# A change to a kernel

A Trainium2 kernel in raw Bass for eight cores. Each change is traced through the code before it is run; then its result is given, and at the end why.

## The inputs

From the reference program:

~~~python
kernel_name = 'mk_seq_postln_d1_jaxref_2048_860b9f'
def setup_inputs(seed: int = 0):
    np.random.seed(seed)
    _w = jnp.asarray
    def _L0_attn_setup():
        import jax, jax.numpy as jnp
        import numpy as np
        D_INNER = 2048
        D_STATE = 16
        DT_RANK = 128
        BATCH = 2
        SEQLEN = 2048
        key = jax.random.key(seed)
        ks = jax.random.split(key, 5)
        x = jax.random.normal(ks[0], (BATCH, SEQLEN, D_INNER), dtype=jnp.float32)
        x_proj_w = jax.random.normal(ks[1], (DT_RANK + 2 * D_STATE, D_INNER), dtype=jnp.float32) * (1.0 / np.sqrt(D_INNER))
        dt_proj_w = jax.random.normal(ks[2], (D_INNER, DT_RANK), dtype=jnp.float32) * (1.0 / np.sqrt(DT_RANK))
        dt_proj_b = jax.random.normal(ks[3], (D_INNER,), dtype=jnp.float32) * 0.1
        a_init = jnp.broadcast_to(jnp.arange(1, D_STATE + 1, dtype=jnp.float32)[None, :], (D_INNER, D_STATE))
        A_log = jnp.log(a_init)
        D_param = jnp.ones((D_INNER,), dtype=jnp.float32)
        return {'x': x, 'x_proj_w': x_proj_w, 'dt_proj_w': dt_proj_w, 'dt_proj_b': dt_proj_b, 'A_log': A_log, 'D_param': D_param}
    _L0_attn_in = _L0_attn_setup()
    def _L0_ffn_setup():
        import jax, jax.numpy as jnp
        import numpy as np
        EPS = 1e-07
        CURVATURE = 1.0
        MAX_NORM_RATIO = 0.99
        B, L, N, K = (4, 2048, 2048, 2048)
        def _ternary_init(key, n, k):
            rand = jax.random.normal(key, (n, k), dtype=jnp.float32)
            threshold = 0.5 * jnp.mean(jnp.abs(rand))
            return jnp.where(rand > threshold, 1.0, jnp.where(rand < -threshold, -1.0, 0.0)).astype(jnp.float32)
        key = jax.random.key(seed)
        kx, kw = jax.random.split(key)
        x = jax.random.normal(kx, (B, L, N), dtype=jnp.float32)
        weight = _ternary_init(kw, N, K)
        scale = jnp.full((K,), 1.0 / np.sqrt(N), dtype=jnp.float32)
        return {'x': x, 'weight': weight, 'scale': scale}
    _L0_ffn_in = _L0_ffn_setup()
    _d = {
        "L0_attn_x": _L0_attn_in["x"],
        "L0_attn_x_proj_w": _L0_attn_in["x_proj_w"],
        "L0_attn_dt_proj_w": _L0_attn_in["dt_proj_w"],
        "L0_attn_dt_proj_b": _L0_attn_in["dt_proj_b"],
        "L0_attn_A_log": _L0_attn_in["A_log"],
        "L0_attn_D_param": _L0_attn_in["D_param"],
        "L0_ffn_weight": _L0_ffn_in["weight"],
        "L0_ffn_scale": _L0_ffn_in["scale"],
    }
    _x0 = _d["L0_attn_x"]
    _d["L0_attn_x"] = jax.random.normal(jax.random.fold_in(jax.random.key(seed), 1), (8, 2048, 2048), dtype=_x0.dtype)
    del _x0
    return _d
~~~

## The kernel

This version passes the check below. Parts that the changes do not touch are left out, as marked.

~~~python
import numpy as np
import ml_dtypes
import concourse.bass as bass
import concourse.mybir as mybir
from concourse.bass_utils import run_bass_kernel_spmd
from contextlib import ExitStack
F32 = mybir.dt.float32
BF16 = mybir.dt.bfloat16
AF = mybir.ActivationFunctionType
ALU = mybir.AluOpType
L = 2048
DM = 2048
NST = 16
TL = 512
NCH = L // TL
NDT = DM // 128
NKT = 16
NTB = TL // 128
NP = NST // 2
# ... lines 20 to 26 stand in the diff
RD = 1.0 / DM
SEMS = (
    "const_in", "xpw_in", "dtw_in", "wc0", "wc1", "xq0", "xq1", "xq2",
    "xq3", "bct_in",
    "bc_scr", "ut0", "ut1", "ut2", "rt_in", "et0", "et1", "w0", "w1",
    "out_st", "memsets",
    "crep0", "crep2", "crep4", "crep6", "crep7", "ht0", "ht1", "ht2",
# ... lines 34 to 45 stand in the diff
NTP = len(TP)
LAST = NCH - 1
S_MEAN = 10
# ... lines 49 to 62 stand in the diff
S_XQ = (20, 30, 44, 74)
S_CAST = 4
# ... lines 65 to 70 left out
NR = 26
NG = 5
# ... lines 73 to 96 stand in the diff
    n = st - S_FFN
    return min(max(2 * n, 0, 4 + FFN_STEP * (n - 2)), NKT * (NDT + 1))
def kt_done(kt):
    return next(st for st in range(STEPS) if ffn_at(st) >= 17 * (kt + 1))
def partial_tiles():
    tiles = []
    for kt in range(NKT):
        st = P_FFN + sum(tiles) // P_STEP
        tiles.append(min((st - 16) // NP + 1, NDT - 2))
    return tiles
PART = partial_tiles()
def part_at(st):
# ... lines 109 to 114 stand in the diff
    return ("u_h", j + 1) if j < 2 else ("u", j - 1)
def gth(k):
    j, p = divmod(k, NP)
    return j * len(GP) + GP.index(p) + 1
class K:
    def build(s):
# ... lines 121 to 133 left out
        s.out_d = dr("out", [L, DM], F32, kind="ExternalOutput").ap()
        s.wbf_d = dr("wbf", [NKT, 128, NDT, 128], BF16, kind="Internal").ap()
        s.bcscr_d = dr("bcscr", [NP, 2 * TL], BF16, kind="Internal").ap()
        with ExitStack() as ctx:
            def sb(name, shape, dt):
                return ctx.enter_context(nc.sbuf_tensor(name, shape, dt))
# ... lines 140 to 146 left out
            s.c_scl = sb("c_scl", [128, NKT], F32)
            s.eye_b = sb("eye_b", [128, 128], BF16)
            s.avg_b = sb("avg_b", [128, 128], BF16)
            s.sel_b = sb("sel_b", [128, 1], BF16)
            s.cw_scl = sb("cw_scl", [128, 1], F32)
# ... lines 152 to 158 stand in the diff
            s.x_b = sb("x_b", [128, 24, TL], BF16)
            s.du_b = sb("du_b", [128, TL], BF16)
            s.bc32 = sb("bc32", [32, TL], BF16)
# ... lines 162 to 166 left out
            s.C_rep = sb("C_rep", [128, len(GP), 2, TL], BF16)
# ... lines 168 to 173 left out
            s.rT = sb("rT", [128, NTB, DM], BF16)
            s.w_sl = sb("w_sl", [128, 2, NDT, 128], BF16)
            s.e_k = sb("e_k", [128, 2, TL], BF16)
            s.eT = sb("eT", [128, NTB, DM], BF16)
            s.r2_b = sb("r2_b", [128, DM], F32)
# ... lines 179 to 181 left out
            s.r2_late = (s.r2_b[:], late_a[:, 0:DM], late_a[:, DM:2 * DM],
                         late_b[:, 0:DM])
            s.junk_late = late_b[:, DM:2 * DM]
            pa = ctx.enter_context(nc.psum_tensor("pa", [128, 2048], F32))
# ... lines 186 to 191 stand in the diff
            s.sem = {nm: ctx.enter_context(nc.semaphore(nm)) for nm in SEMS}
# ... lines 193 to 197 left out
            block.vector(s.vector_program)
# ... lines 199 to 206 stand in the diff
        if kt in (9, 10):
            f = s.c_xpw[:].rearrange("p d r -> p (d r)").bitcast(F32)
            return f[:, (kt - 9) * TL:(kt - 8) * TL]
        if kt in (12, 13):
            f = s.c_dtw[:].bitcast(F32)
            return f[:, (kt - 12) * TL:(kt - 11) * TL]
        q = s.part_x(kt)
        return s.x_b[:, q:q + 2, :].rearrange("p s t -> p (s t)").bitcast(F32)
# ... lines 215 to 217 left out
    def w_rest(s, kt):
        if kt % 4 >= 2:
            return s.w_sl[:, kt % 2, :, :]
# ... lines 221 to 233 stand in the diff
        for out, in_ in ((s.c_dtb, s.dtb_d), (s.c_A, s.alog_d),
                         (s.c_dp, s.dp_d), (s.c_scl, s.scl_d),
# ... lines 236 to 238 left out
        s.sync_ut(e, 0)
# ... lines 240 to 246 stand in the diff
                s.load_w(e, c * NKT + st - 2)
# ... lines 248 to 270 left out
            if 0 < c < NCH:
                s.sync_tokens(e, c - 1, st)
# ... lines 273 to 289 stand in the diff
        if off == 0 and 0 <= i < NDT:
            s.sync_rt(e, c, i)
        for kt in range(NKT):
            if st == kt_done(kt):
                n = c * NKT + kt
                e.wait_ge(S["e_ev"], n + 1)
                if kt == 0 and c > 0:
                    e.wait_ge(S["sq"], c * NTB)
                e.dma_start_transpose(
                    out=s.eT[:, :, kt * 128:(kt + 1) * 128],
                    in_=s.e_k[:, n % 2, :]
# ... lines 301 to 323 stand in the diff
        k = j * NP + TP[w]
        e.wait_ge(S["scan"], k + 1)
# ... lines 326 to 332 left out
        S = s.sem
# ... lines 334 to 346 left out
        S = s.sem
# ... lines 348 to 356 left out
        S = s.sem
# ... lines 358 to 363 left out
    def sync_rt(s, e, c, i):
        S = s.sem
        e.wait_ge(S["r_ev"], c * NDT + i + 1)
        if i == 0 and c > 0:
            e.wait_ge(S["r2"], c * NTB)
        e.dma_start_transpose(
            out=s.rT[:, :, i * 128:(i + 1) * 128],
            in_=s.r_b[:, (c * NDT + i) % NR, :]).then_inc(S["rt_in"], 16)
    def load_w(s, e, g):
        S = s.sem
# ... lines 374 to 385 left out
    def load_w_rest(s, e, kt):
        S = s.sem
        n = PART[kt]
        if kt < 2:
            e.wait_ge(S["ffn_mm"], NCH * NKT)
            e.wait_ge(S["rt_in"], LAST * NDT * 16)
        elif kt < 4:
            e.wait_ge(S["part_mm"], NKT - 3 + kt)
        else:
# ... lines 395 to 401 stand in the diff
        for q in range(4):
# ... lines 403 to 408 left out
        for k in range(NK):
# ... lines 410 to 426 left out
            if c + 1 < NCH and st >= STEPS - NP:
                s.diag_b(e, c + 1, st - (STEPS - NP), S["diag"])
# ... lines 429 to 442 stand in the diff
            e.wait_ge(S["d_mm"], (c * 4 + q - 6) * 4 + 4)
# ... lines 444 to 449 left out
        S = s.sem
# ... lines 451 to 459 left out
        S = s.sem
# ... lines 461 to 469 left out
        S = s.sem
        c, st = divmod(k, STEPS)
# ... lines 472 to 482 left out
        S = s.sem
# ... lines 484 to 492 left out
    def diag_c(s, e, c, w):
        S = s.sem
# ... lines 495 to 497 left out
        e.tensor_tensor(
            s.diagC[:, w, :, :, :],
            s.eye_b[:].unsqueeze(1).unsqueeze(2).broadcast_to(
# ... lines 501 to 508 stand in the diff
            e.wait_ge(row, n_row(c, name))
        if st == S_VAR:
            e.wait_ge(S["mrow_ev"], c + 1)
            tt(t("m2"), t("mean"), t("mean"), ALU.mult).then_inc(row, 1)
            e.wait_ge(S["srr"], (c + 1) * NTB)
            ts(t("srd"), t("srr"), RD, None, ALU.mult).then_inc(row, 1)
            after("srd")
            tt(t("var"), t("srd"), t("m2"), ALU.subtract).then_inc(row, 1)
            after("var")
# ... lines 518 to 535 stand in the diff
            ts(t("a"), t("v"), EPS_F, None, ALU.add).then_inc(row, 1)
# ... lines 537 to 556 stand in the diff
        e.wait_ge(row, n_row(c, "nm", tb))
        tt(t("mm")[:, col], t("nm")[:, col], t("nm")[:, col], ALU.mult
           ).then_inc(row, 1)
        e.wait_ge(row, n_row(c, "mm", tb))
        tt(t("bq")[:, col], t("epse")[:, col], t("mm")[:, col],
           ALU.subtract).then_inc(row, 1)
    def gpsimd_r2(s, e, c, tb):
        S = s.sem
        t = s.t
        row = S["row"]
        col = slice(tb, tb + 1)
# ... lines 568 to 571 left out
        e.tensor_tensor(s.r2_b[:], s.eT[:, tb, :], s.rT[:, tb, :], ALU.add
                        ).then_inc(S["r2"], 1)
        e.tensor_scalar(t("nm0")[:, col], t("r2sum")[:, col], -RD, None,
                        ALU.mult).then_inc(row, 1)
# ... lines 576 to 582 stand in the diff
        col = slice(tb, tb + 1)
        e.wait_ge(S["nmr"], n_a2(LAST - 1, tb))
# ... lines 585 to 606 stand in the diff
        for dt in range(NDT):
# ... lines 608 to 652 left out
        S = s.sem
# ... lines 654 to 665 left out
        S = s.sem
# ... lines 667 to 680 left out
    def tensor_yt(s, e, k):
        S = s.sem
# ... lines 683 to 689 left out
        for tb in range(NTB):
            for n in range(2):
                mm = e.matmul(s.ps_y[:, tb * 128:(tb + 1) * 128],
# ... lines 693 to 697 left out
        S = s.sem
# ... lines 699 to 709 left out
        for tb in range(NTB):
# ... lines 711 to 723 left out
        S = s.sem
# ... lines 725 to 749 left out
    def tensor_ffn(s, e, k, c, st):
        S = s.sem
        if c == 0 and st >= S_SUM and (st - S_SUM) % SUM_GAP == 0:
            g = (st - S_SUM) // SUM_GAP
            if g < NKT:
# ... lines 755 to 757 left out
                for dt in range(NDT):
                    mm = e.matmul(s.ps_f(g)[:, 0:128], s.avg_b[:],
# ... lines 760 to 785 left out
    def mrow_mm(s, e):
        for tb in range(NTB):
            e.matmul(s.ps_m[:, tb:tb + 1],
                     s.mean_b[:, tb * 128:(tb + 1) * 128],
                     s.sel_b[:, 0:1], start=True, stop=True,
                     skip_group_check=True).then_inc(s.sem["mrow_mm"], 1)
    def tensor_part(s, e, st):
        S = s.sem
        for m in range(part_at(st), part_at(st + 1)):
# ... lines 795 to 805 left out
            mm = e.matmul(s.ps_f(kt), s.w_sl[:, g % 2, i, :],
# ... lines 807 to 811 left out
        S = s.sem
# ... lines 813 to 818 left out
    def tensor_rest(s, e):
        S = s.sem
# ... lines 821 to 824 left out
        e.wait_ge(S["mean_ev"], NCH)
# ... lines 826 to 848 stand in the diff
        act = e.activation
        e.wait_ge(S["const_in"], 80)
        act(s.c_A[:], s.c_A[:], AF.Exp).then_inc(S["a_exp"], 1)
# ... lines 852 to 860 left out
        e.wait_ge(S["a_neg"], 1)
# ... lines 862 to 868 stand in the diff
                s.scalar_dae(e, k + 2)
            if p == 1 and j + 2 < NJ:
# ... lines 871 to 887 left out
            if c == 0 and st >= S_SUM + 2 and (st - S_SUM - 2) % SUM_GAP == 0:
                g = (st - S_SUM - 2) // SUM_GAP
                if g < NKT:
                    e.wait_ge(S["ffn_mm"], g + 1)
                    act(s.cw[:, g, :], s.ps_f(g)[:, 0:128], AF.Copy,
                        scale=s.cw_scl[:, 0:1]).then_inc(S["chi_ev"], 1)
            for kt in range(NKT):
                if k == LAST * STEPS + part_done(kt):
                    s.scalar_part(e, kt)
# ... lines 897 to 902 stand in the diff
        if c > 0:
            e.wait_ge(S["bct_in"], c * 16)
            e.wait_ge(S["bc_scr"], c * 16)
        e.activation(s.bc32[:], s.ps_bc, AF.Copy).then_inc(S["bc_ev"], 1)
    def scalar_sp_exp(s, e, j, src):
        S = s.sem
# ... lines 909 to 916 left out
        S = s.sem
# ... lines 918 to 920 left out
    def scalar_dae(s, e, k):
        S = s.sem
# ... lines 923 to 928 left out
        e.activation(s.dae_x[:, k % 3, 0, :], s.delta[:, j % 3, :], AF.Exp,
                     scale=s.c_A[:, n:n + 1])
# ... lines 931 to 934 left out
        S = s.sem
# ... lines 936 to 949 left out
        S = s.sem
# ... lines 951 to 956 left out
    def scalar_r(s, e, j):
        S = s.sem
        e.wait_ge(S["d_mm"], j + 1)
        if j >= NR:
            old = (j - NR) // NDT
            e.wait_ge(S["ffn_mm"], (old + 2) * NKT)
            e.wait_ge(S["rt_in"], (old + 1) * NDT * 16)
        e.activation(s.r_b[:, j % NR, :], s.ps_y, AF.Copy
                     ).then_inc(S["r_ev"], 1)
    def scalar_part(s, e, kt):
        S = s.sem
        e.wait_ge(S["part_mm"], kt + 1)
        if kt < 4:
            e.wait_ge(S["d_mm"], LAST * NDT)
        elif kt in (9, 10):
            e.wait_ge(S["du_mm"], NCH * NDT)
            e.wait_ge(S["bc_mm"], NCH * NDT)
        elif kt in (12, 13):
            e.wait_ge(S["dpre_mm"], NJ)
        elif kt == 15:
            e.wait_ge(S["ut%d" % ((NJ - 2) % 3)], ((NJ - 2) // 3 + 1) * 16)
            e.wait_ge(S["ut%d" % ((NJ - 1) % 3)], ((NJ - 1) // 3 + 1) * 16)
        else:
# ... lines 980 to 985 stand in the diff
        t = s.t
# ... lines 987 to 1005 stand in the diff
                    e.wait_ge(S["et1" if n % 2 else "et0"], n // 2 * 16)
                act(s.e_k[:, n % 2, :], s.ps_f(n), AF.Copy,
                    scale=s.c_scl[:, kt:kt + 1]).then_inc(S["e_ev"], 1)
# ... lines 1009 to 1025 stand in the diff
                    e.wait_ge(S["srr"], (c + 1) * NTB)
                else:
                    e.wait_ge(S["see"], n)
                act(s.r2_b[:], s.eT[:, tb, :], AF.Square,
                    accum_out=t("see")[:, col]).then_inc(S["see"], 1)
        if st == S_VAR + 1:
            after_row("ve")
            act(t("lnve"), t("ve"), AF.Ln).then_inc(S["arow"], 1)
# ... lines 1034 to 1052 stand in the diff
            act(t("ro"), t("lo"), AF.Exp, scale=-1.0).then_inc(S["arow"], 1)
    def scalar_r2(s, e, k):
        S = s.sem
# ... lines 1056 to 1064 stand in the diff
                scale=t("ff")[:, tb:tb + 1],
                accum_out=t("r2sum")[:, tb:tb + 1]).then_inc(S["fe"], 1)
        if r2_at(k, 3):
            s.scalar_r2sq(e, *r2_at(k, 3))
        if r2_at(k, 4):
            c, tb = r2_at(k, 4)
            col = slice(tb, tb + 1)
# ... lines 1072 to 1074 left out
            act(t("lnq")[:, col], t("r2sq")[:, col], AF.Ln, scale=RD,
                bias=t("bq")[:, col]).then_inc(S["lnq"], 1)
            e.wait_ge(S["lnq"], n)
            act(t("rq")[:, col], t("lnq")[:, col], AF.Exp, scale=-0.5
                ).then_inc(S["rq"], 1)
            e.wait_ge(S["rq"], n)
# ... lines 1081 to 1100 stand in the diff
        S = s.sem
        e.memset(s.dae_x[:, :, 1, 0:1], 0.0).then_inc(S["zero_col"], 1)
        e.memset(s.avg_b[:], RD).then_inc(S["memsets"], 1)
# ... lines 1104 to 1116 left out
        for dt in range(NDT):
            e.tensor_scalar(s.c_diag[:, dt, :], s.eye_b[:],
                            s.c_D1[:, dt:dt + 1], None, ALU.mult
                            ).then_inc(S["diag_d"], 1)
        for j in range(2):
# ... lines 1122 to 1131 stand in the diff
                    e.wait_ge(S["chi_ev"], g + 1)
                    e.scalar_tensor_tensor(
                        s.cw[64:65, g, :], s.ps_f(g)[64:65, 0:128],
# ... lines 1135 to 1182 stand in the diff
        j, p = divmod(k, NP)
        if p % 4 == 0 and j > 0:
            e.wait_ge(S["st_ev"], min(j - 1, NJ - NDT - 1) * 2 + p // 4 + 1)
        if k >= NP and p in TP:
            e.wait_ge(S["ht%d" % TP.index(p)], j * 16)
        elif k >= NP:
            e.wait_ge(S["cmul"], gth(k - NP))
        e.wait_ge(S["dae"], k + 1)
        e.wait_ge(S["b_mm"], k + 1)
        if k == 0:
            e.wait_ge(S["zero_col"], 1)
        n = 2 * p
        init = s.state[:, j % NDT, n:n + 1] if c > 0 else 0.0
        e.tensor_tensor_scan(
            s.h[:, p, :, :].rearrange("p n t -> p (n t)"),
            s.dae_x[:, k % 3, :, :].rearrange("p n t -> p (n t)"),
            s.ps_b[:, k % 2, :, :].rearrange("p n t -> p (n t)"),
            init, ALU.mult, ALU.add).then_inc(S["scan"], 1)
# ... lines 1201 to 1236 left out
~~~

## The check

Each version is built for the chip and then run in the instruction-level simulator with its race detector on. The run must end, and the outputs must be finite and agree with the reference within bounds. A version can fail by a data race, a semaphore race, a deadlock, NaN or inf, wrong values, a read of memory that it has not written, or a refusal by the build. The simulator fills memory that was never written with NaN and refuses most reads of bytes that still belong to an earlier tile.

## Change 1, to the kernel above

~~~diff
--- before.py
+++ after.py
@@ -20,7 +20,6 @@
 STEPS = NDT * NP
 NK = NCH * STEPS
 NJ = NCH * NDT
-END = NK + STEPS
 EPS_LN = 1e-5
 EPS_F = 1e-7
 MAXN = 0.99
@@ -34,12 +33,13 @@
     "yt_mm", "bc_mm", "du_mm", "dpre_mm", "b_mm", "y_mm", "d_mm", "mean_mm",
     "mrow_mm", "ffn_mm",
     "a_exp", "d1_add", "d0", "a0", "carry", "zero_col", "bc_ev", "du_ev", "sp_exp", "sp_ln", "dae", "st_ev",
-    "r_ev", "mhi_ev", "mean_ev", "mrow_ev", "chi_ev", "cw_ev", "e_ev", "srr", "see", "see_v",
-    "arow", "fe", "sq", "lnq", "rq",
-    "nmr", "o_ev", "o_ev_v",
-    "a_neg", "diag_d", "diag_h", "diag", "diag_c", "scan", "row", "row_t", "r2", "r2_t",
+    "r_ev", "mhi_ev", "mean_ev", "mrow_ev", "chi_ev", "cw_ev", "e_ev", "srr", "see",
+    "arow", "fe", "sq", "lnq", "rq", "se_mm", "sq_l", "arow_l", "t_a", "t_p",
+    "nmr", "o_ev", "o_ev_v", "cr_l",
+    "a_neg", "diag_d", "diag_h", "diag", "diag_c", "scan", "row", "row_t", "r2",
     "cmul", "u_h", "u",
-    "part_mm", "part_ev", "wr0", "wr1", "wr2", "wr3", "e_ev_v", "o_ev_p",
+    "part_mm", "part_ev", "wr0", "wr1", "wp0", "wp1", "wp2", "wp3",
+    "el0", "el1", "el2", "e_ev_v", "o_ev_p",
 )
 TP = (1, 3, 5)
 GP = (0, 2, 4, 6, 7)
@@ -49,14 +49,14 @@
 S_MROW = 18
 S_FFN = 13
 S_RT = 13
-S_SRR = ((48, 52, 56, 60), (52, 54, 56, 60))
+S_SRR = (48, 52, 56, 60)
 S_VAR = 62
-S_SEE = ((71, 74, 77, 80), (74, 76, 78, 80))
-S_V2 = (82, 83)
-RT_LAST = (119, 119, 120, 120, 121, 121, 123, 123, 125, 125, 127, 127, 128,
+S_SEE = (71, 74, 77, 80)
+S_V2 = 82
+RT_LAST = (120, 121, 121, 123, 123, 125, 125, 127, 127, 127, 127, 127, 128,
            128, 129, 136)
 S_WR = 100
-S_R2 = ((89, 98, 107, 116), (90, 91, 92, 93))
+S_R2 = (89, 98, 107, 116)
 FFN_STEP = 5
 S_BC = 90
 S_DU = 106
@@ -73,24 +73,29 @@
 ROWS = ("m2", "srd", "var", "ve", "epse", "v2r", "v2", "num", "a", "w1", "d",
         "f1", "o", "om", "f2", "ff")
 PER_TB = ("nm0", "nm", "mm", "bq")
-PER_TB_LAST = ("nm", "mm", "bq")
+ROWS_LAST = ("m2", "srd", "var", "ve", "epse", "rs2", "sb", "sums", "v2r",
+             "v2", "num", "a", "d", "rd", "f1", "o", "om", "ro", "f2", "ff",
+             "ffe", "ffs", "mean2", "two", "mm", "q1", "q", "arg", "nmr",
+             "c1")
+AROWS_LAST = ("lv", "v", "w", "lnq", "rq")
+PIECES = ((0, 8), (8, 13), (13, 16))
+NPC = len(PIECES)
 AROWS = ("lnve", "rs2", "lv", "v", "w", "ld", "rd", "lo", "ro")
 def n_row(c, name, tb=None):
-    per = PER_TB if c < LAST else PER_TB_LAST
-    base = c * (len(ROWS) + NTB * len(PER_TB)) if c < LAST else 0
+    base = c * (len(ROWS) + NTB * len(PER_TB))
     if tb is None:
         return base + ROWS.index(name) + 1
-    return base + len(ROWS) + tb * len(per) + per.index(name) + 1
+    return base + len(ROWS) + tb * len(PER_TB) + PER_TB.index(name) + 1
+def n_last(name):
+    return ROWS_LAST.index(name) + 1
 def n_arow(c, name):
     return c * len(AROWS) + AROWS.index(name) + 1
 def n_a2(c, tb):
     return c * NTB + tb + 1
-def r2_step(c, tb):
-    return S_R2[c == LAST][tb]
 def r2_at(k, after):
-    for c in range(NCH):
+    for c in range(LAST):
         for tb in range(NTB):
-            if (c + 1) * STEPS + r2_step(c, tb) + after == k:
+            if (c + 1) * STEPS + S_R2[tb] + after == k:
                 return c, tb
     return None
 def ffn_at(st):
@@ -109,6 +114,10 @@
     return min(max(P_STEP * (st - P_FFN), 0), sum(PART))
 def part_done(kt):
     return P_FFN - (-sum(PART[:kt + 1]) // P_STEP)
+def rest_in(kt):
+    if kt < 2:
+        return "wr%d" % kt, 16
+    return "wp%d" % (kt % 4), (kt + 2) // 4 * 16
 def mean_last(dt):
     return max(107 + dt, NP * dt + 17)
 def tile_u(j):
@@ -152,7 +161,9 @@
             s.state = sb("state", [128, NDT, NST], BF16)
             s.cw = sb("cw", [128, NKT, 128], BF16)
             s.mean_b = sb("mean_b", [128, TL], BF16)
-            s.tok = sb("tok", [128, 37, NTB], F32)
+            s.tok = sb("tok", [128, 44, NTB], F32)
+            s.acc = sb("acc", [128, 2, NTB, NPC], F32)
+            s.sums = sb("sums", [128, 2, NTB], F32)
             s.d0_f = sb("d0_f", [128, 1], F32)
             s.a0_f = sb("a0_f", [128, NP], F32)
             s.carry = sb("carry", [128, 3, NP], BF16)
@@ -186,6 +197,10 @@
             pb = ctx.enter_context(nc.psum_tensor("pb", [128, 2048], F32))
             s.ps_b = pa[:].rearrange("p (k n t) -> p k n t", k=2, n=2)
             s.ps_y = pb[:, 0:512]
+            s.ps_late = lambda kt: (
+                pb[:, 512 + kt % 6 * 512:1024 + kt % 6 * 512] if kt % 6 < 2
+                else pa[:, (kt % 6 - 2) * 512:(kt % 6 - 1) * 512])
+            s.ps_se = pb[:, 0:NTB]
             s.ps_f = lambda g: pb[:, 512 + g % 2 * 512:1024 + g % 2 * 512]
             s.ps_m = pb[:, 1536:2048]
             s.ps_bc = pb[0:32, 1536:2048]
@@ -199,8 +214,6 @@
         return nc
     def x_slot(s, j):
         return s.x_b[:, j % 24, :]
-    def r2(s, c, tb):
-        return s.r2_late[tb] if c == LAST else s.r2_b[:]
     def part(s, kt):
         if kt == 15:
             return s.u_b[:].rearrange("p s t -> p (s t)").bitcast(F32)
@@ -221,13 +234,15 @@
         q = 12 + 4 * (kt % 4)
         return s.r_b[:, q:q + 4, :].rearrange("p s (d k) -> p (s d) k", k=128)
     def e_last(s, kt):
-        return s.g[:, kt % NG, kt // NG % 2, :]
+        if kt < 2 * NG:
+            return s.g[:, kt % NG, kt // NG, :]
+        return s.C_rep[:, kt % NG, kt // NG % 2, :]
     def t(s, name):
         names = ("mean", "srr", "see", "r2sum", "r2sq", "lnq", "rq", "nmr",
                  "nm", "mm", "bq", "m2", "var", "ve", "epse", "lnve", "rs2",
                  "v2r", "v2", "lv", "v", "w", "num", "a", "d", "ld", "rd",
                  "f1", "o", "om", "lo", "ro", "f2", "ff", "srd", "w1",
-                 "nm0")
+                 "nm0", "sb", "ffe", "ffs", "mean2", "two", "arg", "c1")
         return s.tok[:, names.index(name), :]
     def sync_program(s, e):
         S = s.sem
@@ -240,7 +255,7 @@
         s.sync_ut(e, 1)
         for p in GP:
             s.sync_crep(e, 0, p)
-        for k in range(END):
+        for k in range(NK):
             c, st = divmod(k, STEPS)
             j, p = divmod(k, NP)
             if 0 < c < NCH and st in (2, 3):
@@ -273,17 +288,24 @@
             for i in range(NDT):
                 if k == LAST * STEPS + RT_LAST[i]:
                     s.sync_rt(e, LAST, i)
-            if c == NCH and st == 0:
-                s.load_w_rest(e, 2)
-                s.load_w_rest(e, 3)
-            if c == NCH and st == S_FFN:
-                for kt in range(NKT):
-                    s.sync_et_last(e, kt)
-                    if kt + 4 < NKT:
-                        s.load_w_rest(e, kt + 4)
-            if r2_at(k, 6):
+            if r2_at(k, 6) and c < LAST:
                 s.sync_out(e, *r2_at(k, 6))
-        e.wait_ge(S["out_st"], NCH * NTB * 16)
+            if r2_at(k, 9) and c == LAST:
+                s.sync_out(e, *r2_at(k, 9))
+        for i in range(NDT):
+            if LAST * STEPS + RT_LAST[i] >= NK:
+                s.sync_rt(e, LAST, i)
+        for kt in range(NKT):
+            s.sync_et_last(e, kt)
+        for i in range(2 * NTB):
+            tb, half = divmod(i, 2)
+            row = LAST * TL + tb * 128
+            col = slice(half * DM // 2, (half + 1) * DM // 2)
+            e.wait_ge(S["o_ev_v"], i + 1)
+            e.dma_start(out=s.out_d[row:row + 128, col],
+                        in_=s.r2_late[tb][:, col]
+                        ).then_inc(S["out_st"], 16)
+        e.wait_ge(S["out_st"], (LAST * NTB + 2 * NTB) * 16)
     def sync_tokens(s, e, c, st):
         S = s.sem
         i, off = divmod(st - S_RT, 2)
@@ -301,23 +323,21 @@
                 ).then_inc(S["et1" if n % 2 else "et0"], 16)
     def sync_et_last(s, e, kt):
         S = s.sem
-        n = LAST * NKT + kt
         e.wait_ge(S["e_ev_v"], kt + 1)
         if kt == 0:
             e.wait_ge(S["sq"], LAST * NTB)
+        pc = next(q for q in range(NPC) if kt < PIECES[q][1])
         e.dma_start_transpose(
             out=s.eT[:, :, kt * 128:(kt + 1) * 128], in_=s.e_last(kt)
-        ).then_inc(S["et1" if n % 2 else "et0"], 16)
+        ).then_inc(S["el%d" % pc], 16)
     def sync_out(s, e, c, tb):
         S = s.sem
         row = c * TL + tb * 128
-        if c == LAST and tb >= 2:
-            e.wait_ge(S["o_ev_v"], tb - 1)
-        elif c == LAST - 1:
+        if c == LAST - 1:
             e.wait_ge(S["o_ev_p"], tb + 1)
         else:
-            e.wait_ge(S["o_ev"], (c if c < LAST else c - 1) * NTB + tb + 1)
-        e.dma_start(out=s.out_d[row:row + 128, :], in_=s.r2(c, tb)
+            e.wait_ge(S["o_ev"], c * NTB + tb + 1)
+        e.dma_start(out=s.out_d[row:row + 128, :], in_=s.r2_b[:]
                     ).then_inc(S["out_st"], 16)
     def sync_ht(s, e, j, w):
         S = s.sem
@@ -395,7 +415,7 @@
             e.wait_ge(S["ffn_mm"], NCH * NKT + kt - 3)
         e.dma_start(out=s.w_rest(kt)[:, n:NDT, :],
                     in_=s.wbf_d[kt, :, n:NDT, :]
-                    ).then_inc(S["wr%d" % (kt % 4)], 16)
+                    ).then_inc(S[rest_in(kt)[0]], 16)
     def gpsimd_program(s, e):
         S = s.sem
         e.dma_start(out=s.c_xpw[:], in_=s.xpw_d).then_inc(S["xpw_in"], 16)
@@ -429,14 +449,18 @@
             if 1 <= c < NCH and st + 1 in TP:
                 s.diag_c(e, c, TP.index(st + 1))
             if 1 <= c <= LAST:
-                s.token_values(e, c - 1, st, S["row"])
+                s.token_values(e, c - 1, st)
             hit = r2_at(k, 1)
-            if hit and hit[0] < LAST:
+            if hit:
                 s.gpsimd_r2(e, *hit)
             hit = r2_at(k, 5)
             if hit and hit[0] == LAST - 1:
                 s.gpsimd_norm(e, hit[1])
         s.gpsimd_cmul(e, NK - 1)
+        for kt in range(2, NKT):
+            s.load_w_rest(e, kt)
+        for tb in (1, 3):
+            s.norm_r(e, tb, S["t_p"])
     def gpsimd_x(s, e, c, q):
         S = s.sem
         if c * 4 + q >= 6:
@@ -501,8 +525,9 @@
                 [128, NTB, 2, 128]),
             s.bcT[:, :, n:n + 2].unsqueeze(3).broadcast_to(
                 [128, NTB, 2, 128]), ALU.mult).then_inc(S["diag_c"], 1)
-    def token_values(s, e, c, st, row):
-        S = s.sem
+    def token_values(s, e, c, st):
+        S = s.sem
+        row = S["row"]
         t = s.t
         tt, ts = e.tensor_tensor, e.tensor_scalar
         def after(name):
@@ -518,18 +543,14 @@
             ts(t("ve"), t("var"), EPS_LN, None, ALU.add).then_inc(row, 1)
             after("ve")
             ts(t("epse"), t("ve"), EPS_LN, None, ALU.mult).then_inc(row, 1)
-        if st == S_V2[c == LAST]:
-            if c == LAST:
-                e.wait_ge(S["see"], c * NTB + 2)
-                e.wait_ge(S["see_v"], 2)
-            else:
-                e.wait_ge(S["see"], (c + 1) * NTB)
+        if st == S_V2:
+            e.wait_ge(S["see"], (c + 1) * NTB)
             e.wait_ge(S["arow"], n_arow(c, "rs2"))
             tt(t("v2r"), t("see"), t("rs2"), ALU.mult).then_inc(row, 1)
             after("v2r")
             ts(t("v2"), t("v2r"), EPS_F * EPS_F, None, ALU.max
                ).then_inc(row, 1)
-        if st == S_V2[c == LAST] + 2:
+        if st == S_V2 + 2:
             e.wait_ge(S["arow"], n_arow(c, "w"))
             ts(t("num"), t("w"), -1.0, 1.0, ALU.mult, ALU.add
                ).then_inc(row, 1)
@@ -537,20 +558,21 @@
             ts(t("w1"), t("w"), 1.0, None, ALU.add).then_inc(row, 1)
             after("w1")
             tt(t("d"), t("w1"), t("a"), ALU.mult).then_inc(row, 1)
-        if st == S_V2[c == LAST] + 4:
+        if st == S_V2 + 4:
             e.wait_ge(S["arow"], n_arow(c, "rd"))
             tt(t("f1"), t("num"), t("rd"), ALU.mult).then_inc(row, 1)
             after("f1")
             tt(t("o"), t("f1"), t("v"), ALU.mult).then_inc(row, 1)
             after("o")
             ts(t("om"), t("o"), EPS_F, None, ALU.max).then_inc(row, 1)
-        if st == S_V2[c == LAST] + 6:
+        if st == S_V2 + 6:
             e.wait_ge(S["arow"], n_arow(c, "ro"))
             ts(t("f2"), t("ro"), MAXN, 1.0, ALU.mult, ALU.min
                ).then_inc(row, 1)
             after("f2")
             tt(t("ff"), t("f1"), t("f2"), ALU.mult).then_inc(row, 1)
-    def token_mean(s, e, c, tb, row):
+    def token_mean(s, e, c, tb):
+        row = s.sem["row"]
         t = s.t
         tt = e.tensor_tensor
         col = slice(tb, tb + 1)
@@ -576,7 +598,7 @@
         e.wait_ge(row, n_row(c, "nm0", tb))
         e.tensor_tensor(t("nm")[:, col], t("nm0")[:, col],
                         t("mean")[:, col], ALU.subtract).then_inc(row, 1)
-        s.token_mean(e, c, tb, row)
+        s.token_mean(e, c, tb)
     def gpsimd_norm(s, e, tb):
         S = s.sem
         t = s.t
@@ -585,22 +607,21 @@
         e.tensor_scalar(s.r2_b[:], s.r2_b[:], t("rq")[:, col],
                         t("nmr")[:, col], ALU.mult, ALU.add
                         ).then_inc(S["o_ev_p"], 1)
-    def vector_r2(s, e, tb):
-        S = s.sem
-        t = s.t
-        row = S["row_t"]
+    def norm_r(s, e, tb, done):
+        S = s.sem
         col = slice(tb, tb + 1)
-        if tb == 0:
-            e.wait_ge(row, n_row(LAST, "ff"))
-            e.wait_ge(S["out_st"], LAST * NTB * 16)
-        e.scalar_tensor_tensor(
-            s.r2(LAST, tb), s.eT[:, tb, :], t("ff")[:, col], s.rT[:, tb, :],
-            ALU.mult, ALU.add, accum_out=t("r2sum")[:, col]
-        ).then_inc(S["r2_t"], 1)
-        e.wait_ge(S["r2_t"], tb + 1)
-        e.tensor_scalar(t("nm")[:, col], t("r2sum")[:, col], -RD, None,
-                        ALU.mult).then_inc(row, 1)
-        s.token_mean(e, LAST, tb, row)
+        scale, bias = s.t("rq")[:, col], s.t("nmr")[:, col]
+        e.wait_ge(S["rt_in"], NJ * 16)
+        e.wait_ge(S["row_t"], n_last("nmr"))
+        for half in range(2):
+            cols = slice(half * DM // 2, (half + 1) * DM // 2)
+            out, r = s.r2_late[tb][:, cols], s.rT[:, tb, cols]
+            if tb % 2 == 0:
+                e.activation(out, r, AF.Identity, scale=scale, bias=bias
+                             ).then_inc(done, 1)
+            else:
+                e.tensor_scalar(out, r, scale, bias, ALU.mult, ALU.add
+                                ).then_inc(done, 1)
     def tensor_program(s, e):
         S = s.sem
         e.wait_ge(S["xpw_in"], 16)
@@ -826,23 +847,34 @@
         s.ffn_mean(e, 0)
         s.ffn_mean(e, 1)
         s.mrow_mm(e)
+        e.wait_ge(S["scan"], NK)
         for kt in range(2, NKT):
             s.ffn_rest(e, kt, PART[kt], NDT)
             s.ffn_mean(e, kt)
+        e.wait_ge(S["mrow_ev"], NCH)
+        for tb in range(NTB):
+            for kt in range(NKT):
+                if tb == 0:
+                    e.wait_ge(S["e_ev_v"], kt + 1)
+                mm = e.matmul(s.ps_se[:, tb:tb + 1],
+                              s.e_last(kt)[:, tb * 128:(tb + 1) * 128],
+                              s.avg_b[:, 0:1], start=(kt == 0),
+                              stop=(kt == NKT - 1), skip_group_check=True)
+        mm.then_inc(S["se_mm"], 1)
     def ffn_rest(s, e, kt, first, end):
         S = s.sem
         if first == PART[kt]:
             if kt < 2:
                 e.wait_ge(S["part_ev"], NKT - 1 + kt)
-            else:
-                e.wait_ge(S["e_ev_v"], kt - 1)
-            e.wait_ge(S["wr%d" % (kt % 4)], (kt // 4 + 1) * 16)
+            elif kt >= 6:
+                e.wait_ge(S["e_ev_v"], kt - 5)
+            e.wait_ge(S[rest_in(kt)[0]], rest_in(kt)[1])
         for dt in range(first, end):
-            e.matmul(s.ps_f(kt), s.w_rest(kt)[:, dt, :],
+            e.matmul(s.ps_late(kt), s.w_rest(kt)[:, dt, :],
                      s.r_b[:, (LAST * NDT + dt) % NR, :],
                      start=(dt == PART[kt]), stop=False)
     def ffn_mean(s, e, kt):
-        e.matmul(s.ps_f(kt), s.cw[:, kt, :], s.mean_b[:], start=False,
+        e.matmul(s.ps_late(kt), s.cw[:, kt, :], s.mean_b[:], start=False,
                  stop=True).then_inc(s.sem["ffn_mm"], 1)
     def scalar_program(s, e):
         S = s.sem
@@ -862,7 +894,7 @@
         e.wait_ge(S["memsets"], 8)
         s.scalar_dae(e, 0)
         s.scalar_dae(e, 1)
-        for k in range(END):
+        for k in range(NK):
             c, st = divmod(k, STEPS)
             j, p = divmod(k, NP)
             if k + 2 < NK:
@@ -897,6 +929,47 @@
             if c > 0:
                 s.scalar_tokens(e, c - 1, st)
             s.scalar_r2(e, k)
+        s.scalar_last(e)
+    def scalar_last(s, e):
+        S = s.sem
+        act = e.activation
+        t = s.t
+        for kt in range(NKT):
+            if LAST * STEPS + part_done(kt) >= NK:
+                s.scalar_part(e, kt)
+        s.scalar_r(e, NJ - 1)
+        s.scalar_mean(e, LAST)
+        s.scalar_mrow(e, LAST)
+        for tb in range(NTB):
+            s.scalar_srr(e, LAST, tb)
+        for pc, (first, end) in enumerate(PIECES):
+            e.wait_ge(S["el%d" % pc], (end - first) * 16)
+            for tb in range(NTB):
+                n = pc * NTB + tb
+                if pc == 0 and tb == 0:
+                    e.wait_ge(S["srr"], NCH * NTB)
+                if n >= 2:
+                    e.wait_ge(S["sq_l"], n - 1)
+                act(s.r2_b[:, tb % 2 * 1024:tb % 2 * 1024
+                           + (end - first) * 128],
+                    s.eT[:, tb, first * 128:end * 128], AF.Square,
+                    accum_out=s.acc[:, 0, tb, pc:pc + 1]
+                    ).then_inc(S["sq_l"], 1)
+        def after(name):
+            e.wait_ge(S["arow_l"], AROWS_LAST.index(name) + 1)
+        e.wait_ge(S["row_t"], n_last("v2"))
+        act(t("lv"), t("v2"), AF.Ln).then_inc(S["arow_l"], 1)
+        after("lv")
+        act(t("v"), t("lv"), AF.Exp, scale=0.5).then_inc(S["arow_l"], 1)
+        after("v")
+        act(t("w"), t("v"), AF.Exp, scale=-2.0).then_inc(S["arow_l"], 1)
+        e.wait_ge(S["row_t"], n_last("arg"))
+        act(t("lnq"), t("arg"), AF.Ln).then_inc(S["arow_l"], 1)
+        after("lnq")
+        act(t("rq"), t("lnq"), AF.Exp, scale=-0.5).then_inc(S["arow_l"], 1)
+        after("rq")
+        s.norm_r(e, 0, S["t_a"])
+        s.norm_r(e, 2, S["t_a"])
     def scalar_bc(s, e, c):
         S = s.sem
         e.wait_ge(S["bc_mm"], (c + 1) * NDT)
@@ -980,6 +1053,29 @@
             e.wait_ge(S["d_mm"], LAST * NDT + s.part_x(kt) + 2)
         e.activation(s.part(kt), s.ps_f(kt), AF.Copy,
                      scale=s.c_scl[:, kt:kt + 1]).then_inc(S["part_ev"], 1)
+    def scalar_mean(s, e, c):
+        S = s.sem
+        e.wait_ge(S["mean_mm"], (c + 1) * NDT)
+        e.wait_ge(S["ffn_mm"], (c + 1) * NKT)
+        e.activation(s.mean_b[:], s.ps_m, AF.Copy).then_inc(S["mhi_ev"], 1)
+    def scalar_mrow(s, e, c):
+        S = s.sem
+        e.wait_ge(S["mrow_mm"], (c + 1) * NTB)
+        if c > 0:
+            e.wait_ge(S["row"], n_row(c - 1, "var"))
+        e.activation(s.t("mean"), s.ps_m[:, 0:NTB], AF.Copy
+                     ).then_inc(S["mrow_ev"], 1)
+    def scalar_srr(s, e, c, tb):
+        S = s.sem
+        if tb == 0:
+            e.wait_ge(S["rt_in"], (c + 1) * NDT * 16)
+            if c > 0:
+                e.wait_ge(S["out_st"], c * NTB * 16)
+                e.wait_ge(S["row"], n_row(c - 1, "var"))
+        else:
+            e.wait_ge(S["srr"], c * NTB + tb)
+        e.activation(s.r2_b[:], s.rT[:, tb, :], AF.Square,
+                     accum_out=s.t("srr")[:, tb:tb + 1]).then_inc(S["srr"], 1)
     def scalar_tokens(s, e, c, st):
         S = s.sem
         act = e.activation
@@ -987,19 +1083,13 @@
         def after(name):
             e.wait_ge(S["arow"], n_arow(c, name))
         def after_row(name, tb=None):
-            e.wait_ge(S["row" if c < LAST else "row_t"], n_row(c, name, tb))
+            e.wait_ge(S["row"], n_row(c, name, tb))
         if st == S_MEAN + 4:
-            e.wait_ge(S["mean_mm"], (c + 1) * NDT)
-            e.wait_ge(S["ffn_mm"], (c + 1) * NKT)
-            act(s.mean_b[:], s.ps_m, AF.Copy).then_inc(S["mhi_ev"], 1)
+            s.scalar_mean(e, c)
         if st == S_MROW + 1:
-            e.wait_ge(S["mrow_mm"], (c + 1) * NTB)
-            if c > 0:
-                e.wait_ge(S["row"], n_row(c - 1, "var"))
-            act(t("mean"), s.ps_m[:, 0:NTB], AF.Copy
-                ).then_inc(S["mrow_ev"], 1)
+            s.scalar_mrow(e, c)
         for kt in range(NKT):
-            if c < LAST and st == kt_done(kt):
+            if st == kt_done(kt):
                 n = c * NKT + kt
                 e.wait_ge(S["ffn_mm"], n + NKT + 1)
                 if n >= 2:
@@ -1009,17 +1099,9 @@
         for tb in range(NTB):
             col = slice(tb, tb + 1)
             n = c * NTB + tb
-            if st == S_SRR[c == LAST][tb]:
-                if tb == 0:
-                    e.wait_ge(S["rt_in"], (c + 1) * NDT * 16)
-                    if c > 0:
-                        e.wait_ge(S["out_st"], c * NTB * 16)
-                        e.wait_ge(S["row"], n_row(c - 1, "var"))
-                else:
-                    e.wait_ge(S["srr"], n)
-                act(s.r2_b[:], s.rT[:, tb, :], AF.Square,
-                    accum_out=t("srr")[:, col]).then_inc(S["srr"], 1)
-            if st == S_SEE[c == LAST][tb] and not (c == LAST and tb >= 2):
+            if st == S_SRR[tb]:
+                s.scalar_srr(e, c, tb)
+            if st == S_SEE[tb]:
                 if tb == 0:
                     e.wait_ge(S["et0"], (c + 1) * NKT // 2 * 16)
                     e.wait_ge(S["et1"], (c + 1) * NKT // 2 * 16)
@@ -1034,19 +1116,19 @@
             after("lnve")
             act(t("rs2"), t("lnve"), AF.Exp, scale=-1.0
                 ).then_inc(S["arow"], 1)
-        if st == S_V2[c == LAST] + 1:
+        if st == S_V2 + 1:
             after_row("v2")
             act(t("lv"), t("v2"), AF.Ln).then_inc(S["arow"], 1)
             after("lv")
             act(t("v"), t("lv"), AF.Exp, scale=0.5).then_inc(S["arow"], 1)
             after("v")
             act(t("w"), t("v"), AF.Exp, scale=-2.0).then_inc(S["arow"], 1)
-        if st == S_V2[c == LAST] + 3:
+        if st == S_V2 + 3:
             after_row("d")
             act(t("ld"), t("d"), AF.Ln).then_inc(S["arow"], 1)
             after("ld")
             act(t("rd"), t("ld"), AF.Exp, scale=-1.0).then_inc(S["arow"], 1)
-        if st == S_V2[c == LAST] + 5:
+        if st == S_V2 + 5:
             after_row("om")
             act(t("lo"), t("om"), AF.Ln).then_inc(S["arow"], 1)
             after("lo")
@@ -1056,9 +1138,9 @@
         act = e.activation
         t = s.t
         def after_row(c, name, tb=None):
-            e.wait_ge(S["row" if c < LAST else "row_t"], n_row(c, name, tb))
+            e.wait_ge(S["row"], n_row(c, name, tb))
         hit = r2_at(k, 0)
-        if hit and hit[0] < LAST:
+        if hit:
             c, tb = hit
             after_row(c, "ff")
             act(s.eT[:, tb, :], s.eT[:, tb, :], AF.Copy,
@@ -1081,20 +1163,17 @@
             act(t("nmr")[:, col], t("nm")[:, col], AF.Copy,
                 scale=t("rq")[:, col]).then_inc(S["nmr"], 1)
         hit = r2_at(k, 5)
-        if hit and hit[0] != LAST - 1 and not (hit[0] == LAST and hit[1] >= 2):
+        if hit and hit[0] < LAST - 1:
             c, tb = hit
             col = slice(tb, tb + 1)
             e.wait_ge(S["nmr"], n_a2(c, tb))
-            act(s.r2(c, tb), s.r2(c, tb), AF.Identity,
+            act(s.r2_b[:], s.r2_b[:], AF.Identity,
                 scale=t("rq")[:, col], bias=t("nmr")[:, col]
                 ).then_inc(S["o_ev"], 1)
     def scalar_r2sq(s, e, c, tb):
         S = s.sem
-        if c < LAST:
-            e.wait_ge(S["r2"], c * NTB + tb + 1)
-        else:
-            e.wait_ge(S["r2_t"], tb + 1)
-        e.activation(s.eT[:, tb, :], s.r2(c, tb), AF.Square,
+        e.wait_ge(S["r2"], c * NTB + tb + 1)
+        e.activation(s.eT[:, tb, :], s.r2_b[:], AF.Square,
                      accum_out=s.t("r2sq")[:, tb:tb + 1]
                      ).then_inc(S["sq"], 1)
     def vector_program(s, e):
@@ -1122,10 +1201,9 @@
             s.tile_u(e, j, S["u_h"])
         for p in range(NH):
             s.diag_b(e, 0, p, S["diag_h"])
-        for k in range(END):
+        for k in range(NK):
             c, st = divmod(k, STEPS)
-            if k < NK:
-                s.vector_scan(e, k)
+            s.vector_scan(e, k)
             if c == 0 and st >= S_SUM + 3 and (st - S_SUM - 3) % SUM_GAP == 0:
                 g = (st - S_SUM - 3) // SUM_GAP
                 if g < NKT:
@@ -1135,48 +1213,139 @@
                         -float(DM), s.cw[64:65, g, :], ALU.mult,
                         ALU.subtract).then_inc(S["cw_ev"], 1)
             if c > 0 and st == S_MEAN + 5:
-                e.wait_ge(S["mhi_ev"], c)
-                e.tensor_tensor(s.mean_b[32:33, :], s.ps_m[32:33, :],
-                                s.mean_b[32:33, :], ALU.subtract
-                                ).then_inc(S["mean_ev"], 1)
-            if c == NCH:
-                s.vector_last(e, st)
-    def vector_last(s, e, st):
+                s.vector_mean(e, c)
+        s.vector_last(e)
+    def vector_mean(s, e, c):
+        S = s.sem
+        e.wait_ge(S["mhi_ev"], c)
+        e.tensor_tensor(s.mean_b[32:33, :], s.ps_m[32:33, :],
+                        s.mean_b[32:33, :], ALU.subtract
+                        ).then_inc(S["mean_ev"], 1)
+    def vector_last(s, e):
+        S = s.sem
+        s.vector_mean(e, NCH)
+        for kt in range(NKT):
+            e.wait_ge(S["ffn_mm"], NCH * NKT + kt + 1)
+            e.wait_ge(S["part_ev"], kt + 1)
+            e.scalar_tensor_tensor(
+                s.e_last(kt), s.ps_late(kt), s.c_scl[:, kt:kt + 1],
+                s.part(kt), ALU.mult, ALU.add).then_inc(S["e_ev_v"], 1)
+            if kt == 9:
+                s.last_variance(e)
+            if kt >= 11 and kt < 15:
+                s.cross(e, 0, kt - 11)
+        for pc in (1, 2):
+            for tb in range(NTB):
+                s.cross(e, pc, tb)
+        s.last_scale(e)
+        s.last_norm(e)
+        for i in range(2 * NTB):
+            tb, half = divmod(i, 2)
+            cols = slice(half * DM // 2, (half + 1) * DM // 2)
+            e.wait_ge(S["t_p" if tb % 2 else "t_a"], tb // 2 * 2 + half + 1)
+            e.wait_ge(S["row_t"], n_last("c1"))
+            e.scalar_tensor_tensor(
+                s.r2_late[tb][:, cols], s.eT[:, tb, cols],
+                s.t("c1")[:, tb:tb + 1], s.r2_late[tb][:, cols],
+                ALU.mult, ALU.add).then_inc(S["o_ev_v"], 1)
+    def cross(s, e, pc, tb):
+        S = s.sem
+        first, end = PIECES[pc]
+        n = pc * NTB + tb
+        if tb == 0:
+            e.wait_ge(S["el%d" % pc], (end - first) * 16)
+            e.wait_ge(S["rt_in"], NJ * 16)
+        if n >= 2:
+            e.wait_ge(S["cr_l"], n - 1)
+        e.scalar_tensor_tensor(
+            s.junk_late[:, tb % 2 * 1024:tb % 2 * 1024 + (end - first) * 128],
+            s.eT[:, tb, first * 128:end * 128], 1.0,
+            s.rT[:, tb, first * 128:end * 128], ALU.mult, ALU.mult,
+            accum_out=s.acc[:, 1, tb, pc:pc + 1]).then_inc(S["cr_l"], 1)
+    def last_variance(s, e):
         S = s.sem
         t = s.t
-        if st == S_FFN + 6:
-            for kt in range(NKT):
-                e.wait_ge(S["ffn_mm"], NCH * NKT + kt + 1)
-                e.wait_ge(S["part_ev"], kt + 1)
-                if kt >= 2 * NG:
-                    old = LAST * NKT + kt - 2 * NG
-                    e.wait_ge(S["et1" if old % 2 else "et0"],
-                              (old // 2 + 1) * 16)
-                e.scalar_tensor_tensor(
-                    s.e_last(kt), s.ps_f(kt), s.c_scl[:, kt:kt + 1],
-                    s.part(kt), ALU.mult, ALU.add).then_inc(S["e_ev_v"], 1)
-        for tb in (2, 3):
-            if st == S_SEE[1][tb]:
-                if tb == 2:
-                    e.wait_ge(S["et0"], NCH * NKT // 2 * 16)
-                    e.wait_ge(S["et1"], NCH * NKT // 2 * 16)
-                else:
-                    e.wait_ge(S["see_v"], 1)
-                e.scalar_tensor_tensor(
-                    s.junk_late, s.eT[:, tb, :], 1.0, s.eT[:, tb, :],
-                    ALU.mult, ALU.mult, accum_out=t("see")[:, tb:tb + 1]
-                ).then_inc(S["see_v"], 1)
-        s.token_values(e, LAST, st, S["row_t"])
-        hit = r2_at(NK + st, 2)
-        if hit and hit[0] == LAST:
-            s.vector_r2(e, hit[1])
-        for tb in (2, 3):
-            if st == r2_step(LAST, tb) + 5:
-                col = slice(tb, tb + 1)
-                e.wait_ge(S["nmr"], n_a2(LAST, tb))
-                e.tensor_scalar(s.r2(LAST, tb), s.r2(LAST, tb),
-                                t("rq")[:, col], t("nmr")[:, col],
-                                ALU.mult, ALU.add).then_inc(S["o_ev_v"], 1)
+        row = S["row_t"]
+        e.wait_ge(S["mrow_ev"], NCH)
+        e.tensor_tensor(t("m2"), t("mean"), t("mean"), ALU.mult
+                        ).then_inc(row, 1)
+        e.wait_ge(S["srr"], NCH * NTB)
+        e.tensor_scalar(t("srd"), t("srr"), RD, None, ALU.mult
+                        ).then_inc(row, 1)
+        e.wait_ge(row, n_last("srd"))
+        e.tensor_tensor(t("var"), t("srd"), t("m2"), ALU.subtract
+                        ).then_inc(row, 1)
+        e.wait_ge(row, n_last("var"))
+        e.tensor_scalar(t("ve"), t("var"), EPS_LN, None, ALU.add
+                        ).then_inc(row, 1)
+        e.wait_ge(row, n_last("ve"))
+        e.tensor_scalar(t("epse"), t("ve"), EPS_LN, None, ALU.mult
+                        ).then_inc(row, 1)
+        e.reciprocal(t("rs2"), t("ve")).then_inc(row, 1)
+        e.wait_ge(row, n_last("epse"))
+        e.tensor_tensor(t("sb"), t("srd"), t("epse"), ALU.add
+                        ).then_inc(row, 1)
+    def last_scale(s, e):
+        S = s.sem
+        t = s.t
+        row = S["row_t"]
+        ts, tt = e.tensor_scalar, e.tensor_tensor
+        e.wait_ge(S["sq_l"], NPC * NTB)
+        e.wait_ge(S["cr_l"], NPC * NTB)
+        e.tensor_reduce(s.sums[:].rearrange("p s b -> p (s b)"),
+                        s.acc[:].rearrange("p s b q -> p (s b) q"),
+                        mybir.AxisListType.X, ALU.add).then_inc(row, 1)
+        e.wait_ge(row, n_last("sums"))
+        tt(t("v2r"), s.sums[:, 0, :], t("rs2"), ALU.mult).then_inc(row, 1)
+        e.wait_ge(row, n_last("v2r"))
+        ts(t("v2"), t("v2r"), EPS_F * EPS_F, None, ALU.max).then_inc(row, 1)
+        e.wait_ge(S["arow_l"], AROWS_LAST.index("w") + 1)
+        ts(t("num"), t("w"), -1.0, 1.0, ALU.mult, ALU.add).then_inc(row, 1)
+        ts(t("a"), t("v"), EPS_F, None, ALU.add).then_inc(row, 1)
+        e.wait_ge(row, n_last("a"))
+        e.scalar_tensor_tensor(t("d"), t("w"), 1.0, t("a"), ALU.add,
+                               ALU.mult).then_inc(row, 1)
+        e.wait_ge(row, n_last("d"))
+        e.reciprocal(t("rd"), t("d")).then_inc(row, 1)
+        e.wait_ge(row, n_last("rd"))
+        tt(t("f1"), t("num"), t("rd"), ALU.mult).then_inc(row, 1)
+        e.wait_ge(row, n_last("f1"))
+        tt(t("o"), t("f1"), t("v"), ALU.mult).then_inc(row, 1)
+        e.wait_ge(row, n_last("o"))
+        ts(t("om"), t("o"), EPS_F, None, ALU.max).then_inc(row, 1)
+        e.wait_ge(row, n_last("om"))
+        e.reciprocal(t("ro"), t("om")).then_inc(row, 1)
+        e.wait_ge(row, n_last("ro"))
+        ts(t("f2"), t("ro"), MAXN, 1.0, ALU.mult, ALU.min).then_inc(row, 1)
+        e.wait_ge(row, n_last("f2"))
+        tt(t("ff"), t("f1"), t("f2"), ALU.mult).then_inc(row, 1)
+    def last_norm(s, e):
+        S = s.sem
+        t = s.t
+        row = S["row_t"]
+        tt, stt = e.tensor_tensor, e.scalar_tensor_tensor
+        e.wait_ge(S["se_mm"], 1)
+        e.wait_ge(row, n_last("ff"))
+        tt(t("ffe"), s.ps_se, t("ff"), ALU.mult).then_inc(row, 1)
+        tt(t("ffs"), s.sums[:, 0, :], t("ff"), ALU.mult).then_inc(row, 1)
+        e.wait_ge(row, n_last("ffe"))
+        tt(t("mean2"), t("ffe"), t("mean"), ALU.add).then_inc(row, 1)
+        e.wait_ge(row, n_last("ffs"))
+        stt(t("two"), s.sums[:, 1, :], 2.0, t("ffs"), ALU.mult, ALU.add
+            ).then_inc(row, 1)
+        e.wait_ge(row, n_last("mean2"))
+        tt(t("mm"), t("mean2"), t("mean2"), ALU.mult).then_inc(row, 1)
+        e.wait_ge(row, n_last("two"))
+        tt(t("v2r"), t("two"), t("ff"), ALU.mult).then_inc(row, 1)
+        e.wait_ge(row, n_last("q1"))
+        stt(t("v2"), t("v2r"), RD, t("sb"), ALU.mult, ALU.add
+            ).then_inc(row, 1)
+        e.wait_ge(row, n_last("q"))
+        tt(t("arg"), t("v2"), t("mm"), ALU.subtract).then_inc(row, 1)
+        e.wait_ge(S["arow_l"], AROWS_LAST.index("rq") + 1)
+        stt(t("nmr"), t("mean2"), -1.0, t("rq"), ALU.mult, ALU.mult
+            ).then_inc(row, 1)
+        tt(t("c1"), t("ff"), t("rq"), ALU.mult).then_inc(row, 1)
     def vector_scan(s, e, k):
         S = s.sem
         c = k // STEPS
~~~

### Trace

1. Hunks in order.
- `END` goes; engine loops stop at `NK` = 512, with a tail per engine.
- New semaphores: `se_mm`, `sq_l`, `arow_l`, `t_a`, `t_p`, `cr_l`, `wp0..3`, `el0..2`.
- `RT_LAST` retimed; `ROWS_LAST`, `PIECES`, `n_last`, `rest_in` added; `r2_at` covers c < LAST.
- `tok` grows to 44 rows; `acc`, `sums` added.
- PSUM: `ps_late(kt)` over pb banks 1, 2 and pa banks 0 to 3; `ps_se` = pb[:, 0:4], the bank of `ps_y`.
- `e_last` uses `g` for kt < 10, `C_rep` above.
- Sync tail: last `sync_rt`, 16 transposes, 8 half stores.
- `load_w_rest` for kt ≥ 2 moves to GpSimd, on `wp`.
- Tensor tail: `scan` wait, `ps_se` matmuls.
- `scalar_last`, `vector_last`, `cross`, `last_variance`, `last_scale`, `last_norm`, `norm_r`.

2. Row counts. `last_variance` increments `row_t` 7 times (m2 to sb), `last_scale` 13 (sums to ff = 20), `last_norm` 10 (ffe = 21 to c1 = 30). This matches `ROWS_LAST` name by name, with q1 stored in `v2r` and q in `v2`. `t` holds 37 + 7 = 44 names. Every same-engine read has a wait at or above its producer: `two` waits ffs = 22, `q` waits 26 (covers sb), `arg` waits 27 (covers mm = 25). `nmr` and `c1` wait `arow_l` 5, which follows arg = 28.

3. Weights. `rest_in`: kt=2 gives wp2 ≥ 16, kt=4 wp0 ≥ 16, kt=6 wp2 ≥ 32, kt=15 wp3 ≥ 64 (loads 3, 7, 11, 15). Can two loads share a semaphore in flight? Load kt ≥ 4 waits `ffn_mm` ≥ 64+kt−3, the increment of `ffn_mean(kt−4)`, which followed the wait for load kt−4 (on `wr0`, `wr1` for kt = 4, 5, on `wp` above). One per slot at a time. `wr0`, `wr1` get one load each.

4. `ps_late` banks. kt=2..5 write pa after `scan` ≥ 512, so the scans have finished reading `ps_b`. kt=6 reuses pb bank 1 after `e_ev_v` ≥ 1, kt=15 reuses the bank of kt=9 after `e_ev_v` ≥ 10. kt=0, 1 equal `ps_f(0)`, `ps_f(1)` and keep the `part_ev` waits 15, 16. Each reader waits `ffn_mm`.

5. `ps_se` shares the bank of `ps_y`. Its last reader is `scalar_r(NJ-1)`, earlier on ScalarE than `scalar_mrow`; TensorE waits `mrow_ev` ≥ 4. `ffn_rest` for dt=15 also needs that `r_b` tile; that wait sits in lines left out. Four groups share the bank, but each finishes before the next `start`, which clears bits and not data (the Trainium skill, "PSUM — Partial Sum Buffer"). VectorE reads after `se_mm` ≥ 1, with one PSUM input. `avg_b` holds RD, so `ps_se` is the mean of e.

6. `e_last`. kt=0..9 fill `g[:, kt%5, kt//5]`; kt=10..14 give C_rep[0..4, 0], kt=15 gives C_rep[0, 1]. Sixteen distinct places, so the removed `et0/et1` waits guard nothing now. Who last reads `C_rep`? `gpsimd_cmul(NK-1)`. The chain: `scalar_r(63)` waits `d_mm` ≥ 64, `scalar_mrow` follows it, and `last_variance` at kt=9 waits `mrow_ev` ≥ 4 before kt=10. The link from cmul to `d_mm` is in lines left out.

7. `eT` transposes. el0 reaches 128, el1 80, el2 48; both `scalar_last` and `cross` wait the full count, so no partial count is used. The first waits `sq` ≥ 12, the last ScalarE write of `eT` for chunk 2.

8. `rt_in`. k = 384+120 … 384+127 issue tiles 0 to 11 in the loop; 128, 128, 129, 136 go to the tail. Total 64·16 = 1024 = `NJ*16`. `load_w_rest` for kt < 2 waits `rt_in` ≥ 768 at S_WR = 100, before any last-chunk transpose; kt ≥ 2 has no such wait. Tile 0 waits `r2` ≥ 12: `gpsimd_r2(2,3)` runs at st 117, fine.

9. `out_st`. Chunk 2 stores move to offset 9: st 98, 107, 116, 125. `gpsimd_r2` for the next tb sits at 99, 108, 117, after the store it can wait on; its waits are left out. No cycle in the step order. Final: 12 + 8 stores = 320. `scalar_srr(3,0)` waits 192, before any tail store can issue, since those need `o_ev_v`.

10. `r2_late[0]` is `r2_b`. ScalarE writes `r2_b` in srr (chained by `srr`), then in the squares: n=0 waits `srr` ≥ 16, n ≥ 2 waits `sq_l` ≥ n−1, which covers the same half. `norm_r(0)` waits `row_t` ≥ 29, behind `sums`, which waited `sq_l` ≥ 12. The piece width 1024 fits each half. `junk_late` follows the same scheme with `cr_l`. What `late_a` and `late_b` alias is left out; `cross` first writes `junk_late` at kt=11, earlier than the old code, which waited for all transposes. If it aliases a `part` slot of `x_b` (kt=14) or `u_b` (kt=15), it would clobber unread data; those lines are not printed. `cross` does wait `rt_in` ≥ 1024, after all scan work.

11. Scalars shared with chunk 2. Is `t("nmr")`/`t("rq")` overwritten while `gpsimd_norm(3)` reads? The chain: `scalar_srr` waits `out_st` ≥ 192, whose store waited `o_ev_p` ≥ 4; `lv` and `rq` come later on ScalarE, and VectorE waited `srr` ≥ 16. `m2`, written before that `srr` wait, waits `mrow_ev` ≥ 4, which waited `row` ≥ var of chunk 2, the reader of `m2`. `t("mean")` is rewritten by `scalar_mrow(LAST)` while `gpsimd_r2(2,3)` reads `mean` for nm; ScalarE earlier read `bq` for `lnq` at st 120, behind `row`, presumably via `after_row` in left-out lines. That position is the same relative order as printed for other chunks.

12. In `last_norm`, q overwrites `v2`, which ScalarE read for `lv`; VectorE waited `arow_l` ≥ 3. q1 overwrites `v2r`, read by v2 = 10, covered by later `row_t` waits. `mm`, `rs2`, `epse` of chunk 2 were consumed before st 121.

13. Final pass. i=0: t_a ≥ 1; i=3: tb=1, t_p ≥ 2; i=4: t_a ≥ 3; i=7: t_p ≥ 4. These match the order tb 0, 2 and tb 1, 3. `norm_r` waits nmr = 29, and `rq` precedes it. GpSimd touches only SBUF.

14. Deadlock. `scalar_last` does part, r, mean, mrow, srr; VectorE blocks at kt=9 on `srr` ≥ 16, needing `rt_in` 1024. Sync issues the tail `sync_rt` before `sync_et_last`, so it arrives. `cross(0,0)` needs el0, from `e_ev_v` ≥ 8, already met. `mean_mm` ≥ 64 needs `r_ev` 64, issued before `scalar_mean`.

15. Values. Σr2² = srr + ff·(2·cross + ff·see); arg = RD·that + srd + epse − mean2², with mean2 = mean + ff·mean(e). Output rq·r − mean2·rq + ff·rq·e. This equals the normalisation of r + ff·e.

16. Forecast. No printed line yields a certain fault; counts and algebra agree. The riskiest new accesses are the writes to pa, closed by `e.wait_ge(S["scan"], NK)`, and the earlier writes to `C_rep` and `junk_late`, whose closing links are partly left out. A pass is expected, with a data race the next likeliest.

Verdict before the run: it passes the check (chance of passing: 62 in 100).

### Result

The version passed the check. It also gave the right result on a Trainium2 chip.

## Why change 1 passed

A near version failed with a semaphore race:

~~~text
SemaphoreRace: SP (I-1339) increments semaphore 115:et0 from 448 to 464 and is not ordered after Activation (I-16408)'s wait for it >= 448, which can be met by SP (I-1323) (incremented it to 400), SP (I-1327) (incremented it to 416), SP (I-1331) (incremented it to 432), SP (I-1335) (incremented it to 448) and also by SP (I-1327) (incremented it to 416), SP (I-1331) (incremented it to 432), SP (I-1335) (incremented it to 448) and this update: on hardware the wait may pass after either.
~~~

From that version to this one:

~~~diff
--- before.py
+++ after.py
@@ -39,5 +39,6 @@
     "a_neg", "diag_d", "diag_h", "diag", "diag_c", "scan", "row", "row_t", "r2",
     "cmul", "u_h", "u",
-    "part_mm", "part_ev", "wr0", "wr1", "wp0", "wp1", "wp2", "wp3", "e_ev_v", "o_ev_p",
+    "part_mm", "part_ev", "wr0", "wr1", "wp0", "wp1", "wp2", "wp3",
+    "el0", "el1", "el2", "e_ev_v", "o_ev_p",
 )
 TP = (1, 3, 5)
@@ -323,11 +324,11 @@
     def sync_et_last(s, e, kt):
         S = s.sem
-        n = LAST * NKT + kt
         e.wait_ge(S["e_ev_v"], kt + 1)
         if kt == 0:
             e.wait_ge(S["sq"], LAST * NTB)
+        pc = next(q for q in range(NPC) if kt < PIECES[q][1])
         e.dma_start_transpose(
             out=s.eT[:, :, kt * 128:(kt + 1) * 128], in_=s.e_last(kt)
-        ).then_inc(S["et1" if n % 2 else "et0"], 16)
+        ).then_inc(S["el%d" % pc], 16)
     def sync_out(s, e, c, tb):
         S = s.sem
@@ -943,5 +944,5 @@
             s.scalar_srr(e, LAST, tb)
         for pc, (first, end) in enumerate(PIECES):
-            s.wait_pieces(e, end)
+            e.wait_ge(S["el%d" % pc], (end - first) * 16)
             for tb in range(NTB):
                 n = pc * NTB + tb
@@ -970,9 +971,4 @@
         s.norm_r(e, 0, S["t_a"])
         s.norm_r(e, 2, S["t_a"])
-    def wait_pieces(s, e, end):
-        S = s.sem
-        n = LAST * NKT + end
-        e.wait_ge(S["et0"], (n + 1) // 2 * 16)
-        e.wait_ge(S["et1"], n // 2 * 16)
     def scalar_bc(s, e, c):
         S = s.sem
@@ -1258,5 +1254,5 @@
         n = pc * NTB + tb
         if tb == 0:
-            s.wait_pieces(e, end)
+            e.wait_ge(S["el%d" % pc], (end - first) * 16)
             e.wait_ge(S["rt_in"], NJ * 16)
         if n >= 2:
~~~

The weakest place was the hand-off of the last chunk's 16 transposes into `eT`, which ScalarE and VectorE read in pieces before all have landed. The rule comes from the Trainium skill, "DMA: Bandwidth & Descriptors": only a DMA's full increment means its data landed, and when DMAs in flight share a semaphore, a later one's increments can fill an earlier count.

The near version put these transposes on `et0`/`et1`. After three chunks `et0` stands at 24·16 = 384. For `end` = 8, `wait_pieces` has n = 56 and waits (57//2)·16 = 448, meant for kt = 0, 2, 4, 6 (400 to 448, I-1323 to I-1335). `sync_et_last` gates kt = 8 only on `e_ev_v` ≥ 9, so I-1339 (448 to 464) can be in flight while I-16408 waits. Message and skill agree; harm on a chip is not run.

This version sends each piece to `S["el%d" % pc]` and waits `(end - first) * 16`: 128, 80, 48, each the total that semaphore ever receives. In earlier chunks the `et0`/`et1` reuse wait stays safe because the next transpose on that semaphore waits `e_ev`, which ScalarE increments after its wait. Before the change, the last chunk was read only at the final count 512.

The trace in hindsight. Step 7 decided it: `el0`, `el1`, `el2` reach 128, 80, 48 and both readers wait the full count, which is what the near version lacked. One formula in step 15 is wrong as written: read as Σr2², "that" already holds srr, so adding srd would count srr twice. The code stores q1 = ff·(2·cross + ff·see) in `v2r`, and arg = RD·q1 + srd + epse − mean2², so the conclusion of the step stands. Steps 5, 6, 9, 10 and 11 rested on left-out lines: the `r_b` wait before `ffn_rest`, the link from cmul to `d_mm`, the waits of `gpsimd_r2`, the aliasing of `late_a`/`late_b`, and `after_row` before `lnq`. The race-detector pass settles these for the check, including the earlier writes to `C_rep` and `junk_late`; the chip run gave right values.

To carry over. When a change starts reading part of a stream of DMA results early, check that each wait is for the full total of a semaphore that no later in-flight DMA also increments, or that the later DMA is ordered behind the waiter or behind the completion of the DMAs that the wait counts.
